# A change to a kernel

A Trainium2 kernel in raw Bass. Each change is traced through the code before it is run; then its result is given, and at the end why.

## The inputs

From the reference program:

~~~python
kernel_name = 'mk_adaln_d4_jaxref_r8_5e1dcc'
~~~

The reference program's inputs, by name, type and shape:

~~~text
L0_attn_hidden_states: float32 [4, 512, 256]
L0_attn_conv_w: float32 [8192, 1, 4]
L0_attn_w_qkv: float32 [256, 8192]
L0_attn_w_z: float32 [256, 4096]
L0_attn_w_b: float32 [256, 32]
L0_attn_w_a: float32 [256, 32]
L0_attn_w_out: float32 [4096, 256]
L0_attn_dt_bias: float32 [32]
L0_attn_A_log: float32 [32]
L0_attn_norm_w: float32 [128]
L0_ffn_gate_w: float32 [16, 256]
L0_ffn_w1: bfloat16 [16, 176, 256]
L0_ffn_w2: bfloat16 [16, 256, 176]
L0_ffn_w3: bfloat16 [16, 176, 256]
L0_ffn_sw1: bfloat16 [352, 256]
L0_ffn_sw2: bfloat16 [256, 352]
L0_ffn_sw3: bfloat16 [352, 256]
L0_c: float32 [4, 256]
L0_wmod: float32 [256, 1536]
L1_attn_wq: float32 [256, 3072]
L1_attn_wkv_a: float32 [256, 128]
L1_attn_kv_norm_w: float32 [64]
L1_attn_wkv_b: float32 [64, 4096]
L1_attn_wo: float32 [2048, 256]
L1_ffn_wq_gate: int32 [704, 256]
L1_ffn_s_gate: float32 [704]
L1_ffn_wq_up: int32 [704, 256]
L1_ffn_s_up: float32 [704]
L1_ffn_wq_down: int32 [256, 704]
L1_ffn_s_down: float32 [256]
L1_c: float32 [4, 256]
L1_wmod: float32 [256, 1536]
L2_attn_Wq_w: float32 [256, 256]
L2_attn_Wq_b: float32 [256]
L2_attn_Wo_w: float32 [256, 256]
L2_attn_Wo_b: float32 [256]
L2_attn_rms_w: float32 [256]
L2_ffn_select_weight: float32 [8, 256, 8]
L2_ffn_select_mean_diff: float32 [8, 256]
L2_ffn_imp_center: float32 [8]
L2_ffn_imp_slope: float32 [8]
L2_ffn_lora_update: float32 [8, 256, 8]
L2_ffn_lora_degen: float32 [8, 256, 8]
L2_ffn_bias_w: float32 [8, 256]
L2_ffn_debias_w: float32 [8, 256]
L2_c: float32 [4, 256]
L2_wmod: float32 [256, 1536]
L3_attn_Wq: float32 [256, 256]
L3_attn_Wk: float32 [256, 256]
L3_attn_Wv: float32 [256, 256]
L3_attn_Wo: float32 [256, 256]
L3_ffn_W1: float32 [1024, 256]
L3_ffn_W2: float32 [256, 1024]
L3_ffn_W3: float32 [1024, 256]
L3_c: float32 [4, 256]
L3_wmod: float32 [256, 1536]
~~~

## The kernel

This version passes the check below. Parts that the changes do not touch are left out, as marked.

~~~python
from contextlib import ExitStack
import numpy as np
import concourse.bass as bass
from concourse import mybir
ALU = mybir.AluOpType
ACT = mybir.ActivationFunctionType
AX_X = mybir.AxisListType.X
F32 = mybir.dt.float32
BF16 = mybir.dt.bfloat16
# ... lines 10 to 15 stand in the diff
NEG = -1.0e30
KH, RPH, DH = 16, 2, 128
GROUPS = 2 + RPH
TAPS = 4
EXPERTS, EHID, SHID = 16, 176, 352
# ... lines 21 to 29 left out
def after(eng, sem, count):
    if count > 0:
        eng.wait_ge(sem, count)
# ... lines 33 to 36 left out
class Phase:
# ... lines 38 to 42 left out
    def sb(self, name, shape, dt=F32):
        return self.ctx.enter_context(self.nc.sbuf_tensor(f"{self.name}_{name}", shape, dt))
    def sem(self, name):
        s = self.ctx.enter_context(self.nc.semaphore(f"{self.name}_{name}"))
        self.sems.append(s)
        return s
# ... lines 49 to 56 left out
    def __exit__(self, *e):
        return self.ctx.__exit__(*e)
class Core:
    def __init__(self, nc, ctx, dram):
        self.nc, self.dram = nc, dram
# ... lines 62 to 68 stand in the diff
        self.gt = sb("mask_gt", [P, P])
        self.neglt = sb("mask_neglt", [P, P])
        self.causal = sb("mask_causal", [P, P])
        self.blockneg = sb("mask_block", [P, P])
        self.hmask = sb("head_mask", [P, P // DK2])
# ... lines 74 to 76 left out
        self.ones = sb("ones", [P, P])
        self.nhalf = sb("nhalf", [P, 2 * NB * NC])
        self.phalf = sb("phalf", [P, NB * NC])
        self.bank = [ctx.enter_context(nc.psum_tensor(f"bank{i}", [P, 512], F32)) for i in range(8)]
def setup(k):
    nc, d = k.nc, k.dram
    with Phase(nc, "setup") as ph:
        loaded = ph.sem("loaded")
        consts = ph.sem("consts")
        with nc.Block() as block:
            @block.sync
            def _(sp):
                sp.dma_start(k.x[:, :, :, :], d["x"].rearrange("b (t p) d -> p b t d", p=P)).then_inc(loaded, 16)
                for i, m in enumerate((k.ident, k.le, k.gt, k.neglt, k.causal, k.blockneg)):
                    sp.dma_start(m[:, :], d["masks"][i]).then_inc(loaded, 16)
                sp.dma_start(k.hmask[:, :], d["head_mask"]).then_inc(loaded, 16)
                sp.wait_ge(loaded, 16 * 8)
            @block.vector
            def _(dve):
                dve.memset(k.ones[:, :], 1.0).then_inc(consts, 1)
                dve.memset(k.nhalf[:, :], -0.5).then_inc(consts, 1)
                dve.memset(k.phalf[:, :], 0.5).then_inc(consts, 1)
                dve.wait_ge(loaded, 16 * 8)
# ... lines 100 to 172 stand in the diff
    NT = NB * NC
    with Phase(nc, f"ln{layer}{half}") as ph:
        st = ph.sb("stats", [P, NT, 6])
        mv = ph.sb("mv", [P, NT, 2])
        ve = ph.sb("var_eps", [P, NT])
# ... lines 178 to 189 stand in the diff
                    dve.bn_stats(st[:, t, :], k.x[:, t // NC, t % NC, :]).then_inc(stats, 1)
                for t in range(NT):
                    dve.wait_ge(stats, t + 1)
                    dve.bn_aggr(mv[:, t, :], st[:, t, :]).then_inc(aggr, 1)
                dve.wait_ge(aggr, NT)
                dve.tensor_scalar(ve[:, :], mv[:, :, 1], 1.0e-5, None, ALU.add).then_inc(vare, 1)
                dve.wait_ge(rs, 1)
                for t in range(NT):
                    after(dve, turned, t - 3)
                    dve.tensor_scalar(xn[:, t % 4, :], k.x[:, t // NC, t % NC, :], mv[:, t, 0:1], rstd[:, t:t + 1],
                                      ALU.subtract, ALU.mult).then_inc(normed, 1)
            @block.gpsimd
            def _(pool):
                pool.wait_ge(vare, 1)
                pool.tensor_tensor(rstd[:, :], ve[:, :], k.nhalf[:, 0:NT], ALU.pow).then_inc(rs, 1)
                if fill:
                    fill(pool)
            @block.tensor
            def _(pe):
                for t in range(NT):
                    b, c = t // NC, t % NC
                    if c == 0:
                        after(pe, kept, KD * (b - 1))
                    pe.wait_ge(normed, t + 1)
                    for f in range(KD):
                        last = pe.transpose(k.bank[2 * f + b % 2][:, c * P:(c + 1) * P], xn[:, t % 4, f * P:(f + 1) * P],
                                            k.ident[:, :])
                    last.then_inc(turned, 1)
            @block.scalar
            def _(act):
                for b in range(NB):
# ... lines 221 to 228 stand in the diff
        g = k.gate[:, half, b, :] if isinstance(b, int) else k.gate[:, half, bass.ds(b, 1), :].rearrange("p o d -> p (o d)")
        dve.tensor_tensor(tmp[:, i, :, :], banks[i][:, :].rearrange("p (t d) -> p t d", t=2), mask_bc(g, 2),
                          ALU.mult).then_inc(tmp_s, 1)
    for i in range(2):
        xs = k.x[:, b, 2 * i:2 * i + 2, :] if isinstance(b, int) else \
# ... lines 234 to 236 left out
def finish(k):
    nc = k.nc
    with Phase(nc, "finish") as ph:
        stored = ph.sem("stored")
        with nc.Block() as block:
            @block.sync
            def _(sp):
                sp.dma_start(k.dram["out"].rearrange("b (t p) d -> p b t d", p=P), k.x[:, :, :, :]).then_inc(stored, 16)
                sp.wait_ge(stored, 16)
def delta_gates(k, gates, rates):
    nc, d = k.nc, k.dram
    H = KH * RPH
    with Phase(nc, "gates") as ph:
# ... lines 250 to 259 left out
        loaded, proj, taken, rate_s = ph.sem("loaded"), ph.sem("proj"), ph.sem("taken"), ph.sem("rate")
        step, expd, sums, exps = ph.sem("step"), ph.sem("expd"), ph.sem("sums"), ph.sem("exps")
        sig, ex_s, turned, row_s, stored = (ph.sem(n) for n in ("sig", "ex", "turned", "row", "stored"))
        flat = lambda t: t[:, :, :, :].rearrange("p h c b -> p (h c b)")
        with nc.Block() as block:
            @block.sync
            def _(sp):
                sp.dma_start(w[:, :, :], d["L0_wba"].rearrange("(k p) n -> p k n", p=P)).then_inc(loaded, 16)
                sp.dma_start(rows[:, 0, :], d["L0_attn_dt_bias"].partition_broadcast(P)).then_inc(loaded, 16)
                sp.dma_start(rows[:, 1, :], d["L0_attn_A_log"].partition_broadcast(P)).then_inc(loaded, 16)
                sp.wait_ge(row_s, 2)
                out = rates.rearrange("k j c (b t) -> (k j c b) t", b=NB)
                sp.dma_start(out[0:4 * P].rearrange("(m p) t -> p m t", p=P), exT[:, :, :]).then_inc(stored, 16)
                sp.dma_start(out[4 * P:], exT[0:RPH * NC * NB, 0, :]).then_inc(stored, 16)
                sp.wait_ge(stored, 32)
            @block.tensor
            def _(pe):
# ... lines 277 to 285 left out
                g = gates[:, :, 0, :, :].rearrange("p h c b -> p h (c b)")
                for i, m in enumerate((k.le, k.gt, k.ones)):
# ... lines 288 to 292 left out
                last.then_inc(turned, 1)
            @block.scalar
            def _(act):
# ... lines 296 to 300 left out
                act.activation(ex[:, :, :, :].rearrange("p h c b -> p h (c b)"),
                               gates[:, :, 0, :, :].rearrange("p h c b -> p h (c b)"), ACT.Exp).then_inc(ex_s, 1)
                for i in range(3):
                    act.wait_ge(sums, i + 1)
                    act.activation(gates[:, :, 2 + i, :, :].rearrange("p h c b -> p h (c b)"),
                                   k.bank[4 + i][:, :].rearrange("p (h c) -> p h c", h=H), ACT.Exp).then_inc(exps, 1)
                act.wait_ge(taken, 2 * NB)
                act.activation(gates[:, :, 1, :, :], gates[:, :, 1, :, :], ACT.Sigmoid).then_inc(sig, 1)
            @block.vector
            def _(dve):
                for b in range(NB):
                    dve.wait_ge(proj, b + 1)
                    bank = k.bank[b][:, 0:NC * 2 * H].rearrange("p (c h) -> p h c", h=2 * H)
                    dve.tensor_copy(gates[:, :, 1, :, b], bank[:, 0:H, :]).then_inc(taken, 1)
# ... lines 315 to 340 left out
                link(dve.tensor_scalar(gates[:, :, 0, :, :].rearrange("p h c b -> p h (c b)"),
# ... lines 342 to 344 left out
                dve.wait_ge(turned, 1)
# ... lines 346 to 348 left out
def delta_heads(k):
    with Phase(k.nc, "delta") as ph:
        gates = ph.sb("gates", [P, (KH + 1) * RPH, 5, NC, NB])
        rates = k.nc.dram_tensor("delta_rates", (KH + 1, RPH, NC, NB * P), F32).ap()
        delta_gates(k, gates[:, 0:KH * RPH, :, :, :], rates)
        with Phase(k.nc, "dh") as p2:
            delta_pipeline(k, p2, gates, rates)
# ... lines 356 to 366 left out
def delta_pipeline(k, ph, gates, rates):
    nc, d = k.nc, k.dram
    sb, sem = ph.sb, ph.sem
# ... lines 370 to 406 left out
    bank = k.bank
# ... lines 408 to 420 left out
    def turned(q, n):
        return 2 * NC * max(q, 0) + n
    def raw(q, n):
# ... lines 424 to 457 left out
        for kk in range(KD):
            last = pe.matmul(pj_bank(n), w[:, kk, :], k.hT[:, kk, n % NB, :], start=(kk == 0), stop=(kk == KD - 1))
        last.then_inc(s["t_pj"], 1)
    def project_z(pe, q, m):
        if m == 0:
            pe.wait_ge(s["v_cv"], count(q, V_ITEMS))
        elif m == 4:
            pe.wait_ge(s["a_sq"], turned(q, NC))
# ... lines 466 to 473 left out
    def turn_kq(pe, q, n):
# ... lines 475 to 480 left out
        after(pe, s["a_sq"], turned(q, n) if n % NC or q < 0 else 0)
# ... lines 482 to 661 left out
    def tap(act, q, n):
# ... lines 663 to 670 left out
        act.activation(raw(q, n), pj_bank(n), ACT.Copy, scale=taps(n)[:, TAPS - 1:TAPS]).then_inc(s["a_pj"], 1)
    def silu(act, q, n):
        N = count(q, n)
        act.wait_ge(s["v_cv"], N + 1)
        act.activation(raw(q, n), raw(q, n), ACT.Silu).then_inc(s["a_si"], 1)
    def silu_z(act, q, m):
# ... lines 677 to 679 left out
        act.activation(out, bank[PJ_B][:, :], ACT.Silu).then_inc(s["a_z"], 1)
    def squares(act, q, n):
        par, N = (q + 1) % 2, turned(q, n)
        act.wait_ge(s["t_kq"], N + 1)
        if n < NC - 1:
            act.activation(kt[:, par, n, :, :], b4(PJ_B), ACT.Copy)
# ... lines 686 to 689 left out
    def v_scaled(act, t, j):
# ... lines 691 to 696 left out
        for b in range(NB):
            last = act.activation(vs[j][:, b, :], bank[B_AUX][:, b * P:(b + 1) * P], ACT.Copy,
                                  scale=vsc[:, par, c, b:b + 1])
        last.then_inc(h["a_vs"], 1)
    def power(act, t, i, j):
# ... lines 702 to 706 left out
        for o in range(2):
            for half in halves:
                last = act.activation(out[half, :, o, half], src[halves[o], :, half], ACT.Copy)
        last.then_inc(h["a_pb"], 1)
    def power_c(act, t, i, j):
        h = hs[j]
        act.wait_ge(h["t_ct"], 6 * t + i)
        act.activation(cw[j][:, 0, :, :], square(j)[:, :, 0, :], ACT.Copy).then_inc(h["a_c"], 1)
    def z_copy(act, t, j):
# ... lines 716 to 719 left out
        act.activation(zz[j][:, :, :], b4(B_REC[j]), ACT.Copy).then_inc(h["a_zs"], 1)
    def w_copy(act, t, j):
        act.wait_ge(hs[j]["t_w"], t + 1)
        after(act, s["t_wo"], t)
        act.activation(ww[j][:, :, :], b4(B_REC[j]), ACT.Copy).then_inc(hs[j]["a_w"], 1)
# ... lines 725 to 731 left out
    def y_copy(act, t, j):
        q, a = t // NC, t % NC
        act.wait_ge(hs[j]["t_yt"], t + 1)
        if a > 1:
            act.wait_ge(s["v_ss"], turned(q, NC if a == 2 else 2 * NC))
        act.activation(ww[j][:, :, :], b4(B_REC[j]), ACT.Copy).then_inc(hs[j]["a_yt"], 1)
    def scalar_stage(act, t):
        q, a = t // NC, t % NC
        for i in range(6):
# ... lines 741 to 758 left out
            if i == 1:
# ... lines 760 to 764 left out
                if a == 2: silu(act, q, 12)
# ... lines 766 to 768 left out
                if a == 0: silu(act, q, 0)
# ... lines 770 to 776 left out
            if i == 2:
                if a == 0: silu(act, q, 1)
                power_c(act, t, 3, 0)
                if a == 0:
                    tap(act, q, 4)
                    silu(act, q, 2)
# ... lines 783 to 843 left out
    def key_vectors(dve, q):
        par, n = (q + 1) % 2, max(q, 0)
        dve.wait_ge(s["v_ss"], turned(q, NC))
# ... lines 847 to 857 left out
    def query_vectors(dve, q):
        par, n = (q + 1) % 2, max(q, 0)
        dve.wait_ge(s["v_ss"], turned(q, 2 * NC))
# ... lines 861 to 890 left out
        for half in halves:
# ... lines 892 to 905 left out
        for half in halves:
# ... lines 907 to 955 left out
    def normed(dve, t, j):
# ... lines 957 to 1129 left out
        def _(pe):
            pe.wait_ge(s["kq_in"], 32)
            for n in range(V_ITEMS, ITEMS):
                project(pe, -1, n)
            for n in range(2 * NC):
                turn_kq(pe, -1, n)
            kk_prod(pe, -1)
            qk_prod(pe, -1)
        @block.scalar
        def _(act):
            act.wait_ge(s["kq_in"], 32)
            for n in range(V_ITEMS, ITEMS):
                tap(act, -1, n)
                silu(act, -1, n)
            act.wait_ge(s["init_s"], len(zeroed))
            for n in range(2 * NC):
                squares(act, -1, n)
# ... lines 1147 to 1160 left out
        def _(pool):
            for v in zeroed:
                pool.memset(v[tuple([slice(None)] * len(v.shape))], 0.0).then_inc(s["init_s"], 1)
            pool.memset(kq[:, 1, :, :, S - P:], 0.0)
            pool.memset(gates[:, KH * RPH:, :, :, :], 0.0)
            pool.wait_ge(s["init_s"], len(zeroed))
            next_gates(pool, -1, 0)
            for j in HEADS: injected(pool, -1, j)
            value_scale(pool, -1)
            query_scale(pool, -1)
# ... lines 1171 to 1204 left out
            def _(pe):
                for t in range(STAGES):
                    tensor_stage(pe, t)
            @block.scalar
            def _(act):
                for t in range(STAGES):
                    scalar_stage(act, t)
            @block.vector
            def _(dve):
                for t in range(STAGES):
                    vector_stage(dve, t)
            @block.gpsimd
            def _(pool):
                for t in range(STAGES):
                    pool_stage(pool, t, kh)
# ... lines 1220 to 1222 left out
        def _(pe):
            for j in HEADS: v_turn(pe, 0, j)
            for f in (ks, z_prod, w_prod, x_prod, qs, pu, y_turn):
                for j in HEADS: f(pe, 0, j)
            for j in HEADS: w_out(pe, 0, j, more=False)
        @block.scalar
        def _(act):
            for f in (v_scaled, z_copy, w_copy, mean_sq, y_copy):
                for j in HEADS: f(act, 0, j)
        @block.vector
        def _(dve):
            for f in (rhs, zeta, q_state, output, normed):
                for j in HEADS: f(dve, 0, j)
            collect(dve, 0)
        @block.gpsimd
        def _(pool):
            rms(pool, 0)
# ... lines 1240 to 1245 left out
        sl = ph.sb("silu", [P, 2, S])
# ... lines 1247 to 1251 left out
        bank = k.bank
# ... lines 1253 to 1279 left out
                def _(act):
                    for n in range(pair):
                        m = n % tiles
                        act.wait_ge(up_s, n + 1)
                        after(act, hid_s if not weights else prod_s, n - 1)
                        sc = silu_scale[:, m:m + 1] if silu_scale is not None else 1.0
                        act.activation(sl[:, n % 2, :], bank[n % 2][:, :], ACT.Silu, scale=sc).then_inc(silu_s, 1)
# ... lines 1287 to 1312 left out
def experts(k):
# ... lines 1314 to 1316 left out
    with Phase(nc, "moe") as ph:
        w13 = ph.sb("w13", [P, KD, 2, NH0 * P], BF16)
        w2 = ph.sb("w2", [P, NH0, D])
        spread = ph.sb("spread", [P, NH0 * P], BF16)
        hs = ph.sb("h_split", [P, 3, KD, NB, S], BF16)
        shT = ph.sb("sharesT", [P, NB, S], BF16)
        with Phase(nc, "route") as p2:
# ... lines 1324 to 1334 left out
            loaded, gw_in, w2_in, w2_s, cst = (p2.sem(n) for n in ("loaded", "gw_in", "w2_in", "w2", "cst"))
            sco, sig, top, keys, mark = (p2.sem(n) for n in ("sco", "sig", "top", "keys", "mark"))
            st, shr, turned, kept = (p2.sem(n) for n in ("st", "shr", "turned", "kept"))
# ... lines 1338 to 1340 left out
            part = lambda j, i: hs[:, j, :, 2 * i:2 * i + 2, :].rearrange("p k b n -> p k (b n)")
            bankb = lambda i: k.bank[1 + i][:, :].bitcast(BF16)
            def loads(sp):
# ... lines 1344 to 1350 left out
                def _(sp):
                    sp.wait_ge(loaded, 32)
# ... lines 1353 to 1384 left out
                def _(pool):
                    pool.memset(key[:, :, :], -1.0).then_inc(zero, 1)
                    pool.memset(shs[:, :, :], 0.0).then_inc(zero, 1)
                    pool.wait_ge(zero, 2)
                    pool.memset(shs[:, :, 96:97], 1.0).then_inc(zero, 1)
# ... lines 1390 to 1439 left out
        for kk in range(KD):
# ... lines 1441 to 1444 left out
def quantised_mlp(k):
    nc, d = k.nc, k.dram
    with Phase(nc, "qmlp") as ph:
# ... lines 1448 to 1451 left out
        sd = ph.sb("s_down", [P, D])
        su = ph.sb("s_hidden", [P, 2, NH1])
        loaded, made = ph.sem("loaded"), ph.sem("made")
        def loads(sp):
# ... lines 1456 to 1462 left out
            def _(dve):
                dve.wait_ge(loaded, 64)
                dve.tensor_scalar(w[:, :, :, :].rearrange("p k g n -> p (k g n)"), wi[:, :, :, :].rearrange("p k g n -> p (k g n)"),
                                  -128.0, None, ALU.add).then_inc(made, 1)
                dve.tensor_scalar(dw[:, :, :], di[:, :, :], -128.0, None, ALU.add).then_inc(made, 1)
                dve.wait_ge(made, 2)
                dve.tensor_tensor(dw[:, :, :], dw[:, :, :], mask_bc(sd[:, :], NH1), ALU.mult).then_inc(made, 1)
        ph.clear()
        gated_mlp(k, "qmlp_run", NH1, float_up(k, w), dw, silu_scale=su[:, 0, :], up_scale=su[:, 1, :])
def hadamard_mlp(k):
    nc, d = k.nc, k.dram
    with Phase(nc, "hmlp") as ph:
        w = ph.sb("w", [P, KD, 2, HID3])
        dw = ph.sb("dw", [P, NH3, D])
        with Phase(nc, "fwht") as p2:
            va = p2.sb("va", [P, KD, HID3])
            vb = p2.sb("vb", [P, KD, HID3])
            w2_in, up_in, stage, turned, kept = (p2.sem(n) for n in ("w2_in", "up_in", "stage", "turned", "kept"))
            steps = HID3.bit_length() - 1
            def loads(sp):
# ... lines 1483 to 1485 left out
            with nc.Block() as block:
                @block.sync
                def _(sp):
                    sp.wait_ge(up_in, 16)
                @block.vector
                def _(dve):
                    dve.wait_ge(w2_in, 16)
                    for i in range(steps):
                        h = 1 << i
                        src, dst = (va, vb) if i % 2 == 0 else (vb, va)
                        s4 = src[:, :, :].rearrange("p k (n a h) -> p (k n) a h", a=2, h=h)
                        d4 = dst[:, :, :].rearrange("p k (n a h) -> p (k n) a h", a=2, h=h)
                        after(dve, stage, 2 * i)
                        dve.tensor_tensor(d4[:, :, 0, :], s4[:, :, 0, :], s4[:, :, 1, :], ALU.add).then_inc(stage, 1)
                        dve.tensor_tensor(d4[:, :, 1, :], s4[:, :, 0, :], s4[:, :, 1, :], ALU.subtract).then_inc(stage, 1)
                @block.tensor
                def _(pe):
                    pe.wait_ge(stage, 2 * steps)
                    src = va if steps % 2 == 0 else vb
                    for m in range(NH3):
                        for kk in range(KD):
                            last = pe.transpose(k.bank[m // 2][:, (m % 2) * D + kk * P:(m % 2) * D + (kk + 1) * P],
                                                src[:, kk, m * P:(m + 1) * P], k.ident[:, :])
                        if m % 2:
                            last.then_inc(turned, 1)
                @block.scalar
                def _(act):
                    for i in range(NH3 // 2):
                        act.wait_ge(turned, i + 1)
                        act.activation(dw[:, 2 * i:2 * i + 2, :].rearrange("p m n -> p (m n)"), k.bank[i][:, :], ACT.Copy,
                                       scale=HID3 ** -0.5).then_inc(kept, 1)
            p2.clear()
        gated_mlp(k, "hmlp_run", NH3, float_up(k, w), dw)
def attend(k, tag, heads, group, qT, kT, values, oT, blocks=None):
    nc = k.nc
    with Phase(nc, tag) as ph:
# ... lines 1522 to 1531 left out
        turned, kept, summed, out = (ph.sem(n) for n in ("turned", "kept", "summed", "out"))
# ... lines 1533 to 1536 left out
        bank = k.bank
# ... lines 1538 to 1543 left out
        with nc.Block() as block:
# ... lines 1545 to 1586 left out
            def _(dve):
# ... lines 1588 to 1618 left out
                def scale(h, t):
# ... lines 1620 to 1642 left out
                def _(pool):
                    for h, t in tiles:
                        n = NC * h + t
                        pool.wait_ge(share, n + 1)
                        ev = inner(row(h, t))
                        pool.tensor_tensor(ev, ev, row_bc(bc[:, 1, n % 2, 0:keys(t) // BLOCK], BLOCK), ALU.mult)\
                            .then_inc(scaled, 1)
# ... lines 1650 to 1678 left out
def project_out(k, tag, b, groups, oT, wo, bias=None):
# ... lines 1680 to 1686 left out
            def _(pe):
                for t in range(NC):
                    for g in range(groups):
                        last = pe.matmul(k.bank[t // 2][:, (t % 2) * D:(t % 2 + 1) * D], oT[:, g, t * P:(t + 1) * P],
                                         wo[:, g, :], start=(g == 0), stop=(g == groups - 1))
                    if t % 2:
                        last.then_inc(done, 1)
            @block.vector
            def _(dve):
                dve.wait_ge(done, 2)
                src = [k.bank[0], k.bank[1]]
                if bias is not None:
                    for i in range(2):
                        v = y[:, 2 * i:2 * i + 2, :]
                        dve.tensor_tensor(v, bias[:, 2 * i:2 * i + 2, :],
                                          k.bank[i][:, :].rearrange("p (t d) -> p t d", t=2), ALU.add).then_inc(bias_s, 1)
                    dve.wait_ge(bias_s, 2)
                    src = [y[:, 2 * i:2 * i + 2, :].rearrange("p t d -> p (t d)") for i in range(2)]
                add_gated(dve, k, 0, b, src, tmp, tmp_s, out_s, 0)
        ph.clear()
def latent_attention(k):
    nc, d = k.nc, k.dram
    HG = 2
    with Phase(nc, "mla") as ph:
# ... lines 1711 to 1717 left out
        with Phase(nc, "absorb") as p2:
# ... lines 1719 to 1722 left out
            loaded, q_s, v_s, kept = (p2.sem(n) for n in ("loaded", "q", "v", "kept"))
            def loads(sp):
# ... lines 1725 to 1762 left out
        raw = ph.sb("raw", [P, NC, P])
# ... lines 1764 to 1774 left out
            def _(dve):
                dve.memset(vp[:, :, :, :], 0.0).then_inc(zero, 1)
        ph.clear()
        SC = float(np.float32((DN + DR) ** -0.5))
        with nc.Fori(0, NB) as b:
            with Phase(nc, "mla_prep") as p2:
                names = "ht kv raw sq sse rs nrm nw rot rots lat kt ktt vps qa qx qn qs qc qd".split()
                s = {n: p2.sem(n) for n in names}
                with nc.Block() as block:
# ... lines 1784 to 1810 left out
                    def _(act):
# ... lines 1812 to 1824 left out
                        for i in range(2):
                            act.activation(vp[:, i, :, i * RANK:(i + 1) * RANK], kv[:, :, 0:RANK], ACT.Copy).then_inc(s["vps"], 1)
                    @block.gpsimd
                    def _(pool):
                        pool.wait_ge(s["sse"], 1)
                        pool.tensor_tensor(ss[:, 2, :], ss[:, 1, :], k.nhalf[:, 0:NC], ALU.pow).then_inc(s["rs"], 1)
                        pool.wait_ge(s["raw"], 1)
# ... lines 1832 to 1881 left out
def rotary_prep(k, w, keys, vtok):
    nc, d = k.nc, k.dram
    G = P // DK2
    with Phase(nc, "rot_prep") as ph:
# ... lines 1886 to 1897 left out
        biased, gated, added, spread = (ph.sem(n) for n in ("biased", "gated", "added", "spread"))
        bank = k.bank
        with nc.Block() as block:
            @block.sync
            def _(sp):
                for b in range(NB):
                    sp.wait_ge(rotated, b + 1)
                    for i in range(HPG):
                        for odd in range(2):
                            dst = keys[32 * i:32 * i + DK2, b * HPG:(b + 1) * HPG, :].rearrange("p (g o) n -> p o g n", o=2)
                            head = HPG * odd + i
                            sp.dma_start(dst[:, odd, :, :], kr[head * DK2:(head + 1) * DK2, b, :, :]).then_inc(spread, 16)
                sp.wait_ge(spread, 16 * 2 * HPG * NB)
# ... lines 1911 to 1945 left out
            def _(act):
                for s in range(NB + 1):
                    if s < NB:
                        for i in range(2):
# ... lines 1950 to 1952 left out
                            act.activation(htok[:, s % 2, 2 * i:2 * i + 2, :].rearrange("p t d -> p (t d)"), bank[i][:, :],
                                           ACT.Copy).then_inc(tok, 1)
# ... lines 1955 to 1959 left out
                    if s > 0:
# ... lines 1961 to 1966 left out
                        for i in range(2 * KD):
# ... lines 1968 to 1970 left out
                            act.activation((q if i < KD else qsw)[:, b % 2, i % KD, :], bank[4 + i][:, :], ACT.Identity,
                                           bias=w["bq"][:, i:i + 1]).then_inc(qe, 1)
                        for i in range(2):
                            act.wait_ge(vt, 2 * b + i + 1)
                            act.activation(vtok[:, b, 2 * i:2 * i + 2, :].rearrange("p t d -> p (t d)"), bank[2 + i][:, :],
                                           ACT.Copy).then_inc(vts, 1)
# ... lines 1977 to 2012 left out
def rotary_attend(k, w, keys, vtok, values):
    nc = k.nc
    with Phase(nc, "rot_att") as ph:
# ... lines 2016 to 2021 left out
        scored, maxed, turned, shifted = (ph.sem(n) for n in ("scored", "maxed", "turned", "shifted"))
        scoredT, expd, masked, weighed = (ph.sem(n) for n in ("scoredT", "expd", "masked", "weighed"))
        normed, projected, gated, added = (ph.sem(n) for n in ("normed", "projected", "gated", "added"))
        logs, inverted, ready, zero = (ph.sem(n) for n in ("logs", "inverted", "ready", "zero"))
        bank = k.bank
# ... lines 2027 to 2048 left out
        with nc.Block() as block:
            @block.tensor
            def _(pe):
# ... lines 2052 to 2067 left out
                def turn_max(G):
# ... lines 2069 to 2072 left out
                    last.then_inc(turned, 1)
# ... lines 2074 to 2104 left out
                def project(b):
                    pe.wait_ge(normed, 2 * HPG * (b + 1))
# ... lines 2107 to 2130 left out
            def _(dve):
# ... lines 2132 to 2141 left out
                def shift(G):
                    dve.wait_ge(turned, G + 1)
# ... lines 2144 to 2146 left out
                def normalise(G):
# ... lines 2148 to 2150 left out
                    for i in range(2):
                        at = g % 2 * HALF + 32 * i
                        dve.tensor_tensor(oT[at:at + 32, b % 2, g // 2, :], bank[7][i * HALF:i * HALF + 32, :],
                                          rec[i * HALF + 32:(i + 1) * HALF, G % 2, :], ALU.mult).then_inc(normed, 1)
                def add_out(b):
                    for i in range(2):
# ... lines 2157 to 2159 left out
                        dve.tensor_tensor(tmp[:, i, :, :], ring(("out", b, i))[:, :].rearrange("p (t d) -> p t d", t=2),
                                          mask_bc(k.gate[:, 0, b, :], 2), ALU.mult).then_inc(gated, 1)
# ... lines 2162 to 2175 left out
            def _(act):
                def exponent(G, n):
# ... lines 2178 to 2181 left out
                    act.activation(e[:, G % 2 * HPG + i, at:at + width], ring(("exp", G, st, i))[:, 0:width], ACT.Exp,
                                   scale=DK2 ** -0.5).then_inc(expd, 1)
                def invert(G):
                    act.wait_ge(weighed, G + 1)
                    after(act, normed, 2 * (G - 1))
# ... lines 2187 to 2189 left out
                    for i in range(2):
                        own_rec = rec[i * HALF + 32:(i + 1) * HALF, G % 2, :]
                        act.wait_ge(logs, 2 * G + i + 1)
                        act.activation(own_rec, own_rec, ACT.Exp, scale=-1.0).then_inc(inverted, 1)
# ... lines 2194 to 2203 left out
            def _(pool):
# ... lines 2205 to 2214 left out
                for G in range(NG):
                    if G % HPG == 2 and 2 <= G // HPG + 1 < NB:
                        space(G // HPG + 1)
                    for i in range(HPG):
                        pool.wait_ge(expd, nth(G, 1, i))
                        ev = e[:, G % 2 * HPG + i, 0:1024].rearrange("p (a n) -> p a n", a=2)[:, :, 0:P]
                        pool.affine_select(ev, ev, [[0, 2], [1, P]], ALU.is_ge, 0.0, channel_multiplier=-1).then_inc(masked, 1)
                    for i in range(HPG):
                        pool.wait_ge(expd, nth(G, 2, i))
                        ev = e[:, G % 2 * HPG + i, 896:1152].rearrange("p (a n) -> p a n", a=2)
                        pool.affine_select(ev, ev, [[0, 2], [1, P]], ALU.is_ge, 0.0, channel_multiplier=-1).then_inc(masked, 1)
        ph.clear()
def rotary_attention(k):
    nc, d = k.nc, k.dram
    with Phase(nc, "rot") as ph:
# ... lines 2230 to 2234 left out
        loaded, filled = ph.sem("loaded"), ph.sem("filled")
        def loads(sp):
# ... lines 2237 to 2240 left out
        def fill(pool):
# ... lines 2242 to 2244 left out
            for i in range(2):
                ones = values[:, :, :, :, :].rearrange("p r t (h a) n -> p (r t h) a n", a=2)\
                    [:, :, i, 32 + i * DK2:32 + (i + 1) * DK2]
                pool.memset(ones, 1.0).then_inc(filled, 1)
        layernorm(k, 2, 0, loads, fill)
        with nc.Block() as block:
            @block.sync
            def _(sp):
                sp.wait_ge(loaded, 112)
# ... lines 2254 to 2256 left out
def block_prepare(k, w, keys, queries, values):
    nc = k.nc
    with Phase(nc, "blk_prep") as ph:
        projected, evicted, vproj, vkept = (ph.sem(n) for n in ("projected", "evicted", "vproj", "vkept"))
        bank = k.bank
        with nc.Block() as block:
# ... lines 2263 to 2282 left out
            def _(dve):
                for b in range(NB):
                    for n in range(2 * HPG):
                        dve.wait_ge(projected, 2 * HPG * b + n + 1)
                        if n < HPG:
                            dve.tensor_tensor(keys[:, b * HPG + n, :], bank[n][:, :], w["own"][:, :], ALU.add)\
                                .then_inc(evicted, 1)
                        else:
                            dve.scalar_tensor_tensor(queries[:, b * HPG + n - HPG, :], bank[n][:, :], DK2 ** -0.5,
                                                     w["seen"][:, :], ALU.mult, ALU.add).then_inc(evicted, 1)
            @block.scalar
            def _(act):
                for b in range(NB):
                    for i in range(2):
                        act.wait_ge(vproj, 2 * b + i + 1)
                        act.activation(values[:, b, 2 * i:2 * i + 2, :, :].rearrange("p t h n -> p (t h n)"), bank[i][:, :],
                                       ACT.Copy).then_inc(vkept, 1)
        ph.clear()
def block_attend(k, w, keys, queries, values):
# ... lines 2302 to 2304 left out
    with Phase(nc, "blk_att") as ph:
# ... lines 2306 to 2311 left out
        scored, maxed, turned, shifted = (ph.sem(n) for n in ("scored", "maxed", "turned", "shifted"))
# ... lines 2313 to 2316 left out
        bank = k.bank
# ... lines 2318 to 2332 left out
        for n, u in enumerate(users):
# ... lines 2334 to 2350 left out
        with nc.Block() as block:
            @block.tensor
            def _(pe):
# ... lines 2354 to 2369 left out
                def turn_max(G):
# ... lines 2371 to 2374 left out
                    last.then_inc(turned, 1)
# ... lines 2376 to 2443 left out
            def _(dve):
                def maximum(G, st):
                    for i in range(HPG):
                        dve.wait_ge(scored, nth(G, HPG * st + i))
                        after(dve, turned, G - 1)
# ... lines 2449 to 2455 left out
                def shift(G):
                    dve.wait_ge(turned, G + 1)
# ... lines 2458 to 2468 left out
                def add_out(b):
                    for i in range(2):
# ... lines 2471 to 2473 left out
                        dve.tensor_tensor(tmp[:, i, :, :], ring(("out", b, i))[:, :].rearrange("p (t d) -> p t d", t=2),
                                          mask_bc(k.gate[:, 0, b, :], 2), ALU.mult).then_inc(gated, 1)
# ... lines 2476 to 2489 left out
            def _(act):
# ... lines 2491 to 2498 left out
                def take(G):
                    act.wait_ge(summed, G + 1)
                    after(act, shared, G - HPG + 1)
                    act.activation(sums[:, G % HPG, :], bank[7][:, :], ACT.Copy).then_inc(taken, 1)
                def log_sums(b):
                    act.wait_ge(taken, HPG * (b + 1))
                    act.activation(sums[:, :, :], sums[:, :, :], ACT.Ln, bias=w["lift"][:, 0:1]).then_inc(logs, 1)
# ... lines 2506 to 2514 left out
            def _(pool):
                def clear_corners(t, done, upto, G, at, n):
                    for i in range(HPG):
                        pool.wait_ge(upto, nth(G, HPG * n + i))
                        ev = t[:, i, at:at + (1024 if n == 1 else 2 * P)].rearrange("p (a n) -> p a n", a=2)[:, :, 0:P]
                        pool.affine_select(ev, ev, [[0, 2], [1, P]], ALU.is_ge, 0.0, channel_multiplier=-1).then_inc(done, 1)
# ... lines 2521 to 2526 left out
def block_attention(k):
    nc, d = k.nc, k.dram
    with Phase(nc, "blk") as ph:
# ... lines 2530 to 2533 left out
        loaded = ph.sem("loaded")
        with Phase(nc, "blk_in") as p2:
            for n, s in (("wkq", [P, KD, 2 * HPG, P]), ("wv", [P, KD, D]), ("own", [P, S]), ("seen", [P, S])):
                w[n] = p2.sb(n, s)
            def loads(sp):
# ... lines 2539 to 2542 left out
            layernorm(k, 3, 0, loads)
            with nc.Block() as block:
                @block.sync
                def _(sp):
                    sp.wait_ge(loaded, 128)
# ... lines 2548 to 2550 left out
def low_rank_update(k):
    nc, d = k.nc, k.dram
    N, R = LN_N, LN_N * LN_S
    with Phase(nc, "lora") as ph:
# ... lines 2555 to 2568 left out
        gt = ph.sb("gate", [P, NC, N])
# ... lines 2570 to 2576 left out
        loaded, made = ph.sem("loaded"), ph.sem("made")
        def loads(sp):
# ... lines 2579 to 2584 left out
        layernorm(k, 2, 1, loads)
        with nc.Block() as block:
            @block.vector
            def _(dve):
                dve.memset(neg[:, :], -1.0).then_inc(made, 1)
                dve.memset(key[:, :, :], -1.0).then_inc(made, 1)
                dve.memset(bb[:, :, :], 0.0).then_inc(made, 1)
                dve.wait_ge(loaded, 96)
                for kk in range(KD):
                    dve.tensor_tensor(shared[:, kk, :].rearrange("p (n s) -> p n s", s=LN_S),
                                      wu[:, kk, :].rearrange("p (n s) -> p n s", s=LN_S), row_bc(md[:, kk, :], LN_S), ALU.mult).then_inc(made, 1)
        ph.clear()
        names = "ht tk tok pr df nn ssq sco st sig top keys mark pick bt btc out tmp fin".split()
        with nc.Fori(0, NB) as b:
            with Phase(nc, "lora_run") as p2:
                s = {n: p2.sem(n) for n in names}
                pr_bank = k.bank[2][:, :].rearrange("p (t n) -> p t n", t=NC)
                with nc.Block() as block:
# ... lines 2603 to 2627 left out
                    def _(act):
                        for i in range(2):
                            act.wait_ge(s["tk"], i + 1)
                            act.activation(htok[:, 2 * i:2 * i + 2, :].rearrange("p t d -> p (t d)"), k.bank[i][:, :], ACT.Copy)\
# ... lines 2632 to 2643 left out
                        act.activation(bT[:, :, :].rearrange("p t n -> p (t n)"), k.bank[3][:, :], ACT.Copy).then_inc(s["btc"], 1)
# ... lines 2645 to 2688 left out
                        dve.tensor_tensor(y[:, :, :], y[:, :, :], htok[:, :, :], ALU.add).then_inc(s["fin"], 1)
                        dve.wait_ge(s["fin"], 4)
                        add_gated(dve, k, 1, b, [y[:, 2 * i:2 * i + 2, :].rearrange("p t d -> p (t d)") for i in range(2)],
                                  tmp, s["tmp"], s["fin"], 0)
                p2.clear()
# ... lines 2694 to 2710 stand in the diff
def program(nc, dram, upto=None):
    with ExitStack() as ctx:
        k = Core(nc, ctx, dram)
        for name, stage in stages():
            stage(k)
# ... lines 2716 to 2718 left out
def constants(bf16):
# ... lines 2720 to 2741 left out
    scale = f32((DN + DR) ** -0.5)
    c["rope1_q"] = scale * np.stack([np.tile(np.concatenate([-sin, sin], 1).T, (2, 1)), np.tile(cos.T, (4, 1))], 1)
# ... lines 2744 to 2750 left out
    spread = np.zeros((P, NH0 * P), np.float32)
    for part in range(3):
        spread[32 * part:32 * part + EXPERTS] = e == np.arange(EXPERTS)[:, None]
    spread[96:97] = e == EXPERTS
    c["spread"] = spread.astype(bf16)
    return c
def layout(x):
# ... lines 2758 to 2764 left out
    for l in range(4):
        o[f"L{l}_cT"] = t(x[f"L{l}_c"].T)
        o[f"L{l}_wmod"] = x[f"L{l}_wmod"]
# ... lines 2768 to 2832 left out
def kernel(**inputs):
# ... lines 2834 to 2838 left out
    dram = {n[3:]: nc.dram_tensor(n, a.shape, mybir.dt.from_np(a.dtype), kind="ExternalInput").ap()
            for n, a in arrays.items()}
    dram["out"] = nc.dram_tensor("out", (NB, S, D), F32, kind="ExternalOutput").ap()
# ... lines 2842 to 2844 left out
~~~

## The check

Each version is built for the chip and then run in the instruction-level simulator with its race detector on. The run must end, and the outputs must be finite and agree with the reference within bounds. A version can fail by a data race, a semaphore race, a deadlock, NaN or inf, wrong values, a read of memory that it has not written, or a refusal by the build. The simulator fills memory that was never written with NaN and refuses most reads of bytes that still belong to an earlier tile.

## Change 1, to the kernel above

~~~diff
--- before.py
+++ after.py
@@ -10,6 +10,7 @@
 I32 = mybir.dt.int32
 P = 128
 NB, S, D = 4, 512, 256
+LAYERS = 4
 NC = S // P
 KD = D // P
 HALF = P // 2
@@ -62,7 +63,8 @@
         sb = lambda n, s, dt=F32: ctx.enter_context(nc.sbuf_tensor(n, s, dt))
         self.x = sb("x_res", [P, NB, NC, D])
         self.gate = sb("gate", [P, 2, NB, D])
-        self.mod = sb("mod", [P, 4, KD, NB])
+        self.mod = sb("mod", [P, LAYERS, 4, KD, NB])
+        self.later = nc.dram_tensor("later_gates", (LAYERS - 1, 2, P, NB, D), F32).ap()
         self.hT = sb("hT", [P, KD, NB, S])
         self.ident = sb("ident", [P, P])
         self.le = sb("mask_le", [P, P])
@@ -100,73 +102,102 @@
                 for half, full in ((k.ident_h, k.ident), (k.causal_h, k.causal), (k.blockneg_h, k.blockneg)):
                     dve.tensor_copy(half[:, :], full[:, :]).then_inc(consts, 1)
         ph.clear()
-def modulation(k, layer):
+def modulations(k, later):
     nc, d = k.nc, k.dram
-    with Phase(nc, f"mod{layer}") as ph:
-        cT = ph.sb("cT", [P, KD, NB])
-        w = ph.sb("w", [P, KD, 6 * D])
-        cbc = ph.sb("cbc", [P, KD, NB, P])
-        size = ph.sb("size", [P, 2, 2, 2 * D])
-        side = ph.sb("side", [P, 2, 2, 2 * D])
-        loaded, silu, spread = ph.sem("loaded"), ph.sem("silu"), ph.sem("spread")
-        mods, gates, kept = ph.sem("mods"), ph.sem("gates"), ph.sem("kept")
-        size_s, side_s = ph.sem("size"), ph.sem("side")
+    with Phase(nc, "mod") as ph:
+        cT = ph.sb("cT", [P, LAYERS, KD, NB])
+        w = ph.sb("w", [P, 2, KD, 6 * D])
+        cbc = ph.sb("cbc", [P, LAYERS, KD, NB, P])
+        raw = ph.sb("raw", [P, 4, 2 * D])
+        side = ph.sb("side", [P, 4, 2 * D])
+        gate = ph.sb("gate", [P, 2, 2, NB, D])
+        c_in, silu, spread = ph.sem("c_in"), ph.sem("silu"), ph.sem("spread")
+        w_in, stored = [[ph.sem(f"{n}{i}") for i in range(2)] for n in ("w_in", "stored")]
+        mods, mods_kept = ph.sem("mods"), ph.sem("mods_kept")
+        gates, raw_s, side_s = ph.sem("gates"), ph.sem("raw"), ph.sem("side")
+        size_s, gates_kept = ph.sem("size"), ph.sem("gates_kept")
         parts = (0, 1, 3, 4)
+        mod_bank = lambda l: k.bank[5 + l % 2]
+        gate_of = lambda l: k.gate if l == 0 else gate[:, l % 2]
         with nc.Block() as block:
             @block.sync
             def _(sp):
-                sp.dma_start(cT[:, :, :], d[f"L{layer}_cT"].rearrange("(k p) b -> p k b", p=P)).then_inc(loaded, 16)
-                sp.dma_start(w[:, :, :], d[f"L{layer}_wmod"].rearrange("(k p) n -> p k n", p=P)).then_inc(loaded, 16)
+                for l in range(LAYERS):
+                    sp.dma_start(cT[:, l, :, :], d[f"L{l}_cT"].rearrange("(k p) b -> p k b", p=P)).then_inc(c_in, 16)
+                for l in range(LAYERS):
+                    if l > 1:
+                        sp.wait_ge(gates, 4 * (l - 1))
+                    sp.dma_start(w[:, l % 2, :, :], d[f"L{l}_wmod"].rearrange("(k p) n -> p k n", p=P)).then_inc(w_in[l % 2], 16)
+                for l in range(1, LAYERS):
+                    sp.wait_ge(gates_kept, 4 * (l + 1))
+                    sp.dma_start(later[l - 1].rearrange("g p b d -> p g b d"), gate_of(l)).then_inc(stored[l % 2], 16)
+                sp.wait_ge(stored[0], 16)
+                sp.wait_ge(stored[1], 32)
             @block.scalar
             def _(act):
-                act.wait_ge(loaded, 32)
-                act.activation(cT[:, :, :], cT[:, :, :], ACT.Silu).then_inc(silu, 1)
+                act.wait_ge(c_in, 16 * LAYERS)
+                act.activation(cT[:, :, :, :], cT[:, :, :, :], ACT.Silu).then_inc(silu, 1)
                 act.wait_ge(silu, 1)
-                for kk in range(KD):
-                    for b in range(NB):
-                        last = act.activation(cbc[:, kk, b, :], k.ones[:, :], ACT.Copy, scale=cT[:, kk, b:b + 1])
-                last.then_inc(spread, 1)
+                def broadcast(l):
+                    for kk in range(KD):
+                        for b in range(NB):
+                            last = act.activation(cbc[:, l, kk, b, :], k.ones[:, :], ACT.Copy,
+                                                  scale=cT[:, l, kk, b:b + 1])
+                    last.then_inc(spread, 1)
+                broadcast(0)
+                for l in range(LAYERS):
+                    if l + 1 < LAYERS:
+                        broadcast(l + 1)
+                    for n in range(4):
+                        act.wait_ge(gates, 4 * l + n + 1)
+                        after(act, gates_kept, 4 * (l - 1) + n + 1)
+                        act.activation(raw[:, n, :], k.bank[1 + n][:, :], ACT.Copy, scale=4.0).then_inc(raw_s, 1)
             @block.tensor
             def _(pe):
-                pe.wait_ge(loaded, 32)
-                pe.wait_ge(silu, 1)
-                for i, part in enumerate(parts):
-                    for f in range(KD):
-                        for kk in range(KD):
-                            last = pe.matmul(k.bank[0][:, (i * KD + f) * NB:(i * KD + f + 1) * NB],
-                                             w[:, kk, part * D + f * P:part * D + (f + 1) * P], cT[:, kk, :],
-                                             start=(kk == 0), stop=(kk == KD - 1))
-                last.then_inc(mods, 1)
-                pe.wait_ge(spread, 1)
-                for g, part in enumerate((2, 5)):
-                    for b in range(NB):
-                        for kk in range(KD):
-                            last = pe.matmul(k.bank[1 + 2 * g + b // 2][:, (b % 2) * D:(b % 2 + 1) * D],
-                                             cbc[:, kk, b, :], w[:, kk, part * D:(part + 1) * D],
-                                             start=(kk == 0), stop=(kk == KD - 1))
-                        if b % 2:
-                            last.then_inc(gates, 1)
+                for l in range(LAYERS):
+                    pe.wait_ge(w_in[l % 2], 16 * (l // 2 + 1))
+                    pe.wait_ge(silu, 1)
+                    after(pe, mods_kept, 4 * (l - 1))
+                    for i, part in enumerate(parts):
+                        for f in range(KD):
+                            for kk in range(KD):
+                                last = pe.matmul(mod_bank(l)[:, (i * KD + f) * NB:(i * KD + f + 1) * NB],
+                                                 w[:, l % 2, kk, part * D + f * P:part * D + (f + 1) * P], cT[:, l, kk, :],
+                                                 start=(kk == 0), stop=(kk == KD - 1))
+                    last.then_inc(mods, 1)
+                    pe.wait_ge(spread, l + 1)
+                    for g, part in enumerate((2, 5)):
+                        for b in range(NB):
+                            n = 2 * g + b // 2
+                            if b % 2 == 0:
+                                after(pe, raw_s, 4 * (l - 1) + n + 1)
+                            for kk in range(KD):
+                                last = pe.matmul(k.bank[1 + n][:, (b % 2) * D:(b % 2 + 1) * D],
+                                                 cbc[:, l, kk, b, :], w[:, l % 2, kk, part * D:(part + 1) * D],
+                                                 start=(kk == 0), stop=(kk == KD - 1))
+                            if b % 2:
+                                last.then_inc(gates, 1)
             @block.vector
             def _(dve):
-                dve.wait_ge(mods, 1)
-                n = KD * NB
-                for i in range(4):
-                    dve.tensor_scalar(k.mod[:, i, :, :].rearrange("p k b -> p (k b)"), k.bank[0][:, i * n:(i + 1) * n],
-                                      float(i % 2), None, ALU.add).then_inc(kept, 1)
-                for n in range(4):
-                    dve.wait_ge(gates, n + 1)
-                    bank = k.bank[1 + n][:, :]
-                    sz, sd = size[:, n // 2, n % 2, :], side[:, n // 2, n % 2, :]
-                    dve.tensor_scalar(sz, bank, -1.0, None, ALU.mult).then_inc(size_s, 1)
-                    dve.wait_ge(size_s, 3 * n + 1)
-                    dve.tensor_tensor(sz, sz, bank, ALU.max).then_inc(size_s, 1)
-                    dve.tensor_scalar(sd, bank, 0.0, -0.5, ALU.is_ge, ALU.add).then_inc(side_s, 1)
-                    dve.wait_ge(size_s, 3 * n + 2)
-                    dve.tensor_scalar(sz, sz, 0.25, 2.0, ALU.max, ALU.mult).then_inc(size_s, 1)
-                    dve.wait_ge(side_s, n + 1)
-                    dve.wait_ge(size_s, 3 * n + 3)
-                    out = k.gate[:, n // 2, 2 * (n % 2):2 * (n % 2) + 2, :].rearrange("p b d -> p (b d)")
-                    dve.tensor_tensor(out, sd, sz, ALU.mult).then_inc(kept, 1)
+                for l in range(LAYERS):
+                    dve.wait_ge(mods, l + 1)
+                    n = KD * NB
+                    for i in range(4):
+                        dve.tensor_scalar(k.mod[:, l, i, :, :].rearrange("p k b -> p (k b)"),
+                                          mod_bank(l)[:, i * n:(i + 1) * n], float(i % 2), None, ALU.add)\
+                            .then_inc(mods_kept, 1)
+                    if l > 2:
+                        dve.wait_ge(stored[l % 2], 16)
+                    for n in range(4):
+                        dve.wait_ge(raw_s, 4 * l + n + 1)
+                        after(dve, gates_kept, 4 * (l - 1) + n + 1)
+                        dve.tensor_scalar(side[:, n, :], raw[:, n, :], 0.0, -0.5, ALU.is_ge, ALU.add).then_inc(side_s, 1)
+                        dve.wait_ge(side_s, 4 * l + n + 1)
+                        dve.tensor_tensor(raw[:, n, :], raw[:, n, :], side[:, n, :], ALU.mult).then_inc(size_s, 1)
+                        dve.wait_ge(size_s, 4 * l + n + 1)
+                        out = gate_of(l)[:, n // 2, 2 * (n % 2):2 * (n % 2) + 2, :].rearrange("p b d -> p (b d)")
+                        dve.scalar_tensor_tensor(out, raw[:, n, :], 0.5, side[:, n, :], ALU.max, ALU.mult)\
+                            .then_inc(gates_kept, 1)
         ph.clear()
 def layernorm(k, layer, half, loads=None, fill=None):
     nc = k.nc
@@ -178,12 +209,17 @@
         rstd = ph.sb("rstd", [P, NT])
         xn = ph.sb("xn", [P, 4, D])
         stats, aggr, vare, rs = ph.sem("stats"), ph.sem("aggr"), ph.sem("vare"), ph.sem("rs")
-        normed, turned, kept = ph.sem("normed"), ph.sem("turned"), ph.sem("kept")
+        normed, turned, kept, gate_in = ph.sem("normed"), ph.sem("turned"), ph.sem("kept"), ph.sem("gate_in")
         with nc.Block() as block:
-            if loads:
-                @block.sync
-                def _(sp):
+            fetch = (layer, 1) if half == 0 else (layer + 1, 0)
+            @block.sync
+            def _(sp):
+                if 0 < fetch[0] < LAYERS:
+                    sp.dma_start(k.gate[:, fetch[1], :, :], k.later[fetch[0] - 1, fetch[1]]).then_inc(gate_in, 16)
+                if loads:
                     loads(sp)
+                if 0 < fetch[0] < LAYERS:
+                    sp.wait_ge(gate_in, 16)
             @block.vector
             def _(dve):
                 for t in range(NT):
@@ -221,8 +257,8 @@
                     act.wait_ge(turned, NC * (b + 1))
                     for f in range(KD):
                         act.activation(k.hT[:, f, b, :], k.bank[2 * f + b % 2][:, :], ACT.Identity,
-                                       bias=k.mod[:, 2 * half, f, b:b + 1],
-                                       scale=k.mod[:, 2 * half + 1, f, b:b + 1]).then_inc(kept, 1)
+                                       bias=k.mod[:, layer, 2 * half, f, b:b + 1],
+                                       scale=k.mod[:, layer, 2 * half + 1, f, b:b + 1]).then_inc(kept, 1)
         ph.clear()
 def add_gated(dve, k, half, b, banks, tmp, tmp_s, out_s, n0):
     for i in range(2):
@@ -2694,17 +2730,14 @@
 def stages():
     return [
         ("setup", lambda k: setup(k)),
-        ("mod0", lambda k: modulation(k, 0)),
+        ("mods", lambda k: modulations(k, k.later)),
         ("ln00", lambda k: layernorm(k, 0, 0)),
         ("a0", lambda k: delta_heads(k)),
         ("f0", lambda k: experts(k)),
-        ("mod1", lambda k: modulation(k, 1)),
         ("a1", lambda k: latent_attention(k)),
         ("f1", lambda k: quantised_mlp(k)),
-        ("mod2", lambda k: modulation(k, 2)),
         ("a2", lambda k: rotary_attention(k)),
         ("f2", lambda k: low_rank_update(k)),
-        ("mod3", lambda k: modulation(k, 3)),
         ("a3", lambda k: block_attention(k)),
         ("f3", lambda k: hadamard_mlp(k)),
     ]
~~~

### Trace

1. Hunks, in order.
   - `LAYERS = 4` is added.
   - `k.mod` becomes `[P, 4, 4, KD, NB]`, and a DRAM tensor `later_gates` of shape (3, 2, 128, 4, 256) is added.
   - `modulation` becomes `modulations`. It has `w` in 2 slots, `cT` and `cbc` per layer, `raw` and `side` in 4 slots, and `gate` in 2 slots. Banks 1-4 hold gates and banks 5/6 hold mods. New semaphores are `c_in`, `w_in0/1`, `stored0/1`, `mods_kept`, `raw` and `gates_kept`.
   - `layernorm` gains a gate fetch on SP with `gate_in`.
   - The `k.mod` read is indexed by `layer`.
   - `stages()` keeps one modulation stage in place of four.

2. Size. `k.mod` goes from 128 to 512 bytes per partition, a growth of 384 bytes that persists in all phases. Inside "mod": `w` 24,576, `cbc` 16,384, `raw` 8,192, `side` 8,192, `gate` 16,384 and `cT` 128, about 72 KiB. The visible persistent tensors (x 16 KiB, gate 8, hT 16, and masks and constants of a few KiB) leave that phase far below 208 KiB. Totals of other phases rest on omitted lines, and their growth is small.

3. Weights. Is `w[:, l % 2]` overwritten while still read? Layers 0 and 1 load at once into slots 0 and 1. Layer 2 waits `gates >= 4` and layer 3 waits `gates >= 8`. The fourth gate increment of layer 0 sits on the last matmul of that layer, and the mods matmuls were issued earlier. The Trainium skill's tensor page says matmuls complete in program order, so all readers of slot 0 are done.
   PE waits `16 * (l // 2 + 1)`, which is 16, 16, 32, 32 on `w_in0, w_in1, w_in0, w_in1`. The second load on a semaphore is issued only after PE has passed the 16 wait. No two loads in flight share one of these semaphores.

4. Can `c_in` be met early? Four DMAs share it, but the only wait is for 64, the full sum. ACT then applies Silu in place and waits `silu >= 1`. PE also waits `silu`, so its read of `cT[:, l, kk, :]` follows both the DMA and the activation.

5. Broadcasts. ACT runs `broadcast(0)`, `broadcast(1)`, four evictions, `broadcast(2)`, and so on. PE waits `spread >= l + 1`. Each layer has its own `cbc` slot, so nothing is overwritten. `spread` reaches 4 after `broadcast(3)` at l=2, and PE at l=3 needs 4. ACT's queue is strict FIFO, and the increment is on the last write.

6. Mods banks. PE writes bank 5, 6, 5, 6. At l=2, `after(pe, mods_kept, 4)` covers DVE's four reads of bank 5 for layer 0. At l=3 it waits 8, covering bank 6. At l=1 the count is 0, and bank 6 has no earlier user in this phase. DVE may read bank 5 while PE fills bank 6, which are different banks. Each (i, f) group uses 4 columns and finishes before the next start, so clearing bits does not harm finished sums. The eight groups span 32 columns, and DVE reads 8 per `i`, two f by four b, which matches.

7. Gate banks. For layer l and index n, PE waits `raw_s >= 4(l-1)+n+1` before b even. ACT's read of bank 1+n in layer l-1 carries exactly that increment. ACT waits `gates >= 4l+n+1`, incremented after b odd, so both halves are in. No engine other than ACT reads banks 1-4 now, and DVE stays on 5/6. No collision is left there.

8. `raw` and `side` reuse. ACT overwrites `raw[:, n]` in layer l after `gates_kept >= 4(l-1)+n+1`; that increment is the last reader of `raw[:, n]` and `side[:, n]` in layer l-1. DVE writes `side` under the same bound. Within one item, side is written, `side_s >= 4l+n+1` is awaited, raw is multiplied in place, `size_s` is awaited, then the final op runs. At l=3, n=3 all four bounds are 16, except the reuse bound, which is 12. Each read-after-write on DVE has its wait.

9. Values. With bank value x, raw is 4x, side is ±0.5, the product is 2|x|, and max with 0.5 times side gives ±max(2|x|, 0.5)/2. The old form is ±0.5 · 2 · max(|x|, 0.25). These agree: x = -0.1 gives -0.25 in both, and x = 0.6 gives 0.6 in both. Scaling by powers of two is exact. `scalar_tensor_tensor` takes its operands in the order that `block_prepare` uses, with SBUF inputs on all partitions starting at 0. `activation` Copy with a float scale reads PSUM and writes fp32 SBUF, which ScalarE may do.

10. Gate slots. Layer 0 goes to `k.gate`, 1 to slot 1, 2 to slot 0, 3 to slot 1. Does layer 3 overwrite slot 1 before its store has read it? DVE at l=3 waits `stored[1] >= 16`. SP issues layer 1's store after `gates_kept >= 8`, and the only other `stored[1]` increment is layer 3's store, behind `gates_kept >= 16`. So 16 means all of layer 1. SP ends with `stored[0] >= 16` and `stored[1] >= 32`, which are the true totals.

11. Could this circle? SP needs `gates >= 8` before issuing stores. PE's layer 1 gates need `raw_s` 1..4, which ACT gives from layer 0. `gates_kept` 8 needs only DVE layers 0 and 1. DVE layer 3 then needs the layer 1 store, which depends on nothing of layer 3. PE at l=3 needs `mods_kept >= 8`, or 12 less one layer: the formula gives 4·(3-1)=8. DVE's layer 2 mods may still be reading bank 5, while PE writes bank 6. That is consistent with step 6. No cycle appears.

12. DRAM path. `later[l - 1]` rearranged to p g b d has shape [128, 2, 4, 256], matching `gate[:, l % 2]`. The final dimension is contiguous. Fetches: ln(0,0) none; ln(0,1) gets (1,0); ln(1,0) gets (1,1); ln(2,0) gets (2,1); ln(3,1) asks for layer 4 and is skipped. (2,0) comes in ln(1,1) and (3,0) in ln(2,1). Each goes into the gate half opposite to the one the present half-layer uses, whose previous user is the stage before. SP waits `gate_in >= 16` in that block. The `layernorm` calls of some stages are in omitted lines; the visible ones, (2,0), (2,1) and (3,0), fit.

13. The `sync` function is now always declared; for ln(0,0) its body emits nothing. `loads(sp)` still runs when given, and its semaphores are separate from `gate_in`. `k.mod[:, layer, 2 * half, f, b:b+1]` reads the shift written with i = 2·half and the scale with i odd, offset by 1.0, for a layer written in "mods".

14. Forecast. The riskiest new access is DVE's layer 3 write of gate slot 1 against the layer 1 store, and `dve.wait_ge(stored[l % 2], 16)` closes it. The fetch into `k.gate` is closed by its half being idle and by `gate_in`. What remains is the small persistent growth and unseen users of `k.mod`. No fault follows from the printed lines, so a pass is expected.

Verdict before the run: it passes the check (chance of passing: 88 in 100).

### Result

The version passed the check. It also gave the right result on a Trainium2 chip.

## Why change 1 passed

A near version failed with a semaphore race:

~~~text
SemaphoreRace: PE (I-199) waits for semaphore $103 mod_w_in >= 16, which can be met by SP (I-102) (incremented it to 16) and also by SP (I-103) (incremented it to 32): on hardware the wait may pass after either.
~~~

From that version to this one:

~~~diff
--- before.py
+++ after.py
@@ -112,8 +112,9 @@
         side = ph.sb("side", [P, 4, 2 * D])
         gate = ph.sb("gate", [P, 2, 2, NB, D])
-        c_in, w_in, silu, spread = ph.sem("c_in"), ph.sem("w_in"), ph.sem("silu"), ph.sem("spread")
+        c_in, silu, spread = ph.sem("c_in"), ph.sem("silu"), ph.sem("spread")
+        w_in, stored = [[ph.sem(f"{n}{i}") for i in range(2)] for n in ("w_in", "stored")]
         mods, mods_kept = ph.sem("mods"), ph.sem("mods_kept")
         gates, raw_s, side_s = ph.sem("gates"), ph.sem("raw"), ph.sem("side")
-        size_s, gates_kept, stored = ph.sem("size"), ph.sem("gates_kept"), ph.sem("stored")
+        size_s, gates_kept = ph.sem("size"), ph.sem("gates_kept")
         parts = (0, 1, 3, 4)
         mod_bank = lambda l: k.bank[5 + l % 2]
@@ -127,9 +128,10 @@
                     if l > 1:
                         sp.wait_ge(gates, 4 * (l - 1))
-                    sp.dma_start(w[:, l % 2, :, :], d[f"L{l}_wmod"].rearrange("(k p) n -> p k n", p=P)).then_inc(w_in, 16)
+                    sp.dma_start(w[:, l % 2, :, :], d[f"L{l}_wmod"].rearrange("(k p) n -> p k n", p=P)).then_inc(w_in[l % 2], 16)
                 for l in range(1, LAYERS):
                     sp.wait_ge(gates_kept, 4 * (l + 1))
-                    sp.dma_start(later[l - 1].rearrange("g p b d -> p g b d"), gate_of(l)).then_inc(stored, 16)
-                sp.wait_ge(stored, 16 * (LAYERS - 1))
+                    sp.dma_start(later[l - 1].rearrange("g p b d -> p g b d"), gate_of(l)).then_inc(stored[l % 2], 16)
+                sp.wait_ge(stored[0], 16)
+                sp.wait_ge(stored[1], 32)
             @block.scalar
             def _(act):
@@ -154,5 +156,5 @@
             def _(pe):
                 for l in range(LAYERS):
-                    pe.wait_ge(w_in, 16 * (l + 1))
+                    pe.wait_ge(w_in[l % 2], 16 * (l // 2 + 1))
                     pe.wait_ge(silu, 1)
                     after(pe, mods_kept, 4 * (l - 1))
@@ -186,5 +188,5 @@
                             .then_inc(mods_kept, 1)
                     if l > 2:
-                        dve.wait_ge(stored, 16 * (l - 2))
+                        dve.wait_ge(stored[l % 2], 16)
                     for n in range(4):
                         dve.wait_ge(raw_s, 4 * l + n + 1)
~~~

The easiest break is in the weight loads of the `mod` phase. SP issues the layer 0 and layer 1 loads with no wait between them, because `if l > 1` starts the waits at layer 2. PE must know that layer 0's weights have landed.

This version gives each slot its own semaphore: `.then_inc(w_in[l % 2], 16)` is met by `pe.wait_ge(w_in[l % 2], 16 * (l // 2 + 1))`, so the waits are 16, 16, 32, 32. The second load of a slot follows `sp.wait_ge(gates, 4 * (l - 1))`. PE can raise `gates` that far only after it passed the slot's wait for 16. One load at a time therefore counts on each semaphore.

The near version put all loads on one `w_in`. Its message names PE I-199 waiting for `mod_w_in >= 16`, which SP I-102 or SP I-103 can meet. They raise it to 16 and to 32, so they are the first two loads on it, those of layers 0 and 1. The rule in the message is that a wait must not be satisfiable by different unordered increments. The Trainium skill's DMA page gives the physical reason: each load's engines finish independently, so two loads in flight can fill one count together before the first has landed. PE could then multiply partly stale weights; no chip result is shown for that version.

The trace in hindsight. Step 3 decided it: it lists the waits 16, 16, 32, 32 and shows that no two loads in flight share a semaphore. Step 10 does the same for `stored`. A false step: step 12 says "the visible ones, (2,0), (2,1) and (3,0)"; `layernorm(k, 0, 0)` in `stages()` is printed too, so there are four. The conclusion stands, since (0,0) fetches nothing. The list of fetches in step 12 also leaves one out: ln(3,0) fetches (3,1), under the same rule as the others. Step 12 also leaned on left-out lines for the calls (0,1), (1,0), (1,1) and (3,1), and step 2 left the space totals of other phases open. The passing run settles both for the simulator and the build, and the stated chip result agrees.

To carry over. When a change prefetches into two slots by DMA, check that no wait that counts one load can be met by another load in flight with it. A semaphore for each slot ensures this when a slot's next load is issued only after a wait has shown that its previous load has landed.
